# A change to a kernel

A Trainium2 kernel in raw Bass for eight cores. Each change is traced through the code before it is run; then its result is given, and at the end why.

## The inputs

From the reference program:

~~~python
kernel_name = 'mk_adaln_d1_jaxref_r4_1ace7e'
~~~

The reference program's inputs, by name, type and shape, before any split over the cores:

~~~text
L0_attn_hidden_states: float32 [4, 512, 1024]
L0_attn_in_proj_w: float32 [1024, 4096]
L0_attn_conv_w: float32 [2048, 4]
L0_attn_conv_b: float32 [2048]
L0_attn_x_proj_w: float32 [96, 2048]
L0_attn_dt_proj_w: float32 [2048, 64]
L0_attn_dt_bias: float32 [2048]
L0_attn_A_log: float32 [2048, 16]
L0_attn_D_param: float32 [2048]
L0_attn_out_proj_w: float32 [1024, 2048]
L0_attn_dt_ln_w: float32 [64]
L0_attn_B_ln_w: float32 [16]
L0_attn_C_ln_w: float32 [16]
L0_ffn_W_res: float32 [16, 1024]
L0_ffn_W_pre: float32 [4, 1024]
L0_ffn_W_post: float32 [4, 1024]
L0_ffn_H_res_base: float32 [4, 4]
L0_ffn_H_pre_base: float32 [4]
L0_ffn_H_post_base: float32 [4]
L0_ffn_gate: float32 [1]
L0_ffn_W_branch: float32 [256, 256]
L0_c: float32 [4, 1024]
L0_wmod: float32 [1024, 6144]
~~~

## The kernel

This version passes the check below. Parts that the changes do not touch are left out, as marked.

~~~python
from contextlib import ExitStack
import concourse.bass as bass
from concourse import mybir
F32, F32R = mybir.dt.float32, mybir.dt.float32r
ALU = mybir.AluOpType
ACT = mybir.ActivationFunctionType
AX = mybir.AxisListType.X
CORES = 8
P = 128
B, L, H = 4, 512, 1024
DIN, N, K, R = 2048, 16, 4, 64
TM = B * L // CORES
T = 2 * TM
M0 = T - TM
TT, MT = T // P, TM // P
KH, KD = H // P, DIN // P
E = R + 2 * N
S, C = 4, 256
NL = S * S + 2 * S
# ... lines 20 to 24 left out
GK = 4
NG = KD // GK
STEPS = NG * N
HR, VR, UR, BR, WR = 8, 6, 8, 4, 5
HEAD = 4
EXTRA = 2
OTHER_MOD = 8
# ... lines 32 to 46 stand in the diff
class Steps:
    def __init__(self, eng, sem):
        self.eng, self.sem, self.n = eng, sem, 0
    def mark(self, ins):
        ins.then_inc(self.sem, 1)
        self.n += 1
# ... lines 53 to 76 stand in the diff
          w_out, ln_w, averages, w_mod_cols, w_mod, W_logits, bases, gate, W_branch, out):
    b_rows = nc.dram_tensor("b_rows", (N, T), F32).ap()
    with ExitStack() as ctx:
        def sb(name, shape):
            return ctx.enter_context(nc.sbuf_tensor(name, shape, F32))
        with ExitStack() as first:
            def part(name, shape):
                return first.enter_context(nc.sbuf_tensor(name, shape, F32R))
            hT_parts = [part(f"hT_part{i}", [P, KH, T]) for i in range(2)]
            pairs = [part(f"w_parts{i}", [P, 2, H]) for i in range(HEAD - 1)]
            part("x_proj_place", [P, KD // 2, TM])
            pairs.append(part(f"w_parts{HEAD - 1}", [P, 2, H]))
            part("xc_place", [P, HEAD, T])
            pairs += [part(f"w_parts{HEAD + i}", [P, 2, H]) for i in range(EXTRA)]
        u_sb = sb("u_sb", [P, UR, T])
        vy = sb("vy", [P, VR + MT, T])
        hring = sb("hring", [P, HR, T])
        bbc = sb("bbc", [P, BR, T])
        z_sb = sb("z_sb", [P, KD, TM])
        xc_sb = sb("xc_sb", [P, KD, T])
        dt_sb = sb("dt_sb", [P, KD, T])
        tmp = sb("tmp", [P, 6, T])
        zth = sb("zth", [P, GK, TM])
        wring = sb("wring", [P, WR, H])
        hT = sb("hT", [P, KH, T])
        idn = sb("idn", [P, P])
        flags = sb("flags", [P, 2])
        corner = sb("corner", [P, P])
        mod_parts = sb("mod_parts", [P, T])
        ccol = sb("ccol", [P, 2, KH])
        ccb = sb("ccb", [P, KH, 32])
# ... lines 108 to 110 left out
        dtb = sb("dtb", [P, KD])
        alog = sb("alog", [P, KD, N])
        dsc = sb("dsc", [P, KD])
        dpw = sb("dpw", [R, DIN])
        lnw = sb("lnw", [E, 1])
        avg = sb("avg", [E + 1, E])
        nrm = sb("nrm", [E + 1, T])
        ccm = sb("ccm", [P, MT, 2 * N])
# ... lines 119 to 121 left out
        wlg = sb("wlg", [P, KH, NL])
        base = sb("base", [P, NL])
        gcol = sb("gcol", [P, 4])
        wbr = sb("wbr", [P, C // P, C])
        ps = [ctx.enter_context(nc.psum_tensor(f"bank{i}", [P, T], F32)) for i in range(6)]
        pair = ctx.enter_context(nc.psum_tensor("bank_pair", [P, 2, T], F32))
        ps += [pair[:, i] for i in range(2)]
        c_ps = pair[:].rearrange("p a t -> p (a t)")
# ... lines 130 to 136 stand in the diff
            act_own pool_own dve_own corner_done dt_read parts_ready sum_mm hc_ready acc_done y_copied w_high w_split hT_high hT_split""".split()
        s = {n: ctx.enter_context(nc.semaphore(n)) for n in names}
        x4 = vy[:].rearrange("p (q a) t -> p q (a t)", q=TT)
        xn = xc_sb[:, KD // 2:KD].rearrange("p (q a) t -> p q (a t)", q=TT)
        modw = [dt_sb[:, 4 * r:4 * r + 4].rearrange("p (i a) t -> p i (a t)", i=2) for r in range(4)]
# ... lines 142 to 148 stand in the diff
        def vslot(i):
# ... lines 150 to 155 stand in the diff
            return z_sb[:, GK * g:GK * g + GK]
        def wslot(i):
            return wring[:, i % WR]
        def w_parts(kt):
            return pairs[kt if kt < HEAD + EXTRA else (kt - HEAD - EXTRA) % HEAD]
        def skv(i, lo, n):
            return dt_sb[:, 14, lo + i * 64:lo + i * 64 + n]
        x1 = dt_sb[:, 0:4].rearrange("p (q a) t -> p q (a t)", q=MT)
        h2 = dt_sb[:, 4:8].rearrange("p (q a) t -> p q (a t)", q=MT)
        h2T = dt_sb[:, 8:12].rearrange("p a (b t) -> p (a b) t", t=TM)
        prod = dt_sb[:, 12:14]
        preT = dt_sb[:, 12].rearrange("p (q c) -> p q c", q=MT)
        sq_out = hring[:, 0:2].rearrange("p a t -> p (a t)")
        yp = hring[:, 2:6].rearrange("p (q a) t -> p q (a t)", q=MT)
        gated = [t.rearrange("p (i a) t -> p i (a t)", i=S) for t in (vy[:, 0:8], xc_sb[:, 0:8])]
        diag = tmp[:].rearrange("p a (b c) -> p (a b) c", c=P)
        xres = u_sb[:, 0:4].rearrange("p (q a) t -> p q (a t)", q=MT)
        Tb = xc_sb[:, 8, 0:MT * S * S]
# ... lines 174 to 181 left out
        def slot_in(prefix, ring, i):
            return s[f"{prefix}{i % ring}"], 16 * (i // ring + 1)
        @block.sync
        def _(sp):
            early = [(c_bc, c_row.partition_broadcast(P)), (ccol[:, 0], c_cols), (idn[:], ident), (flags[:], carry)]
            for dst, src in early:
                sp.dma_start(dst, src).then_inc(s["early_in"], 16)
# ... lines 189 to 202 left out
            def load_w(i):
                if i >= WR:
                    sp.wait_ge(*used(i - WR))
                if i < W_MOD:
                    src = w_in[i].rearrange("p k c -> p (k c)")
                elif i < W_OUT:
                    src = w_mod[(i - W_MOD) // QUARTERS, (i - W_MOD) % QUARTERS]
                else:
                    src = w_out[i - W_OUT]
                sem, _ = slot_in("w_in", WR, i)
                sp.dma_start(wslot(i), src).then_inc(sem, 16)
            def load_b(step):
                if step >= BR:
                    sp.wait_ge(s["v_ready"], GK // 2 * (step - BR + 1))
                sem, _ = slot_in("b_in", BR, step)
                sp.dma_start(bbc[:, step % BR], b_rows[step % N].partition_broadcast(P)).then_inc(sem, 16)
# ... lines 219 to 227 left out
            for dst, src in conv:
                sp.dma_start(dst, src).then_inc(s["conv_in"], 16)
# ... lines 230 to 235 left out
            for dst, src in later:
                sp.dma_start(dst, src).then_inc(s["later_in"], 16)
# ... lines 238 to 240 left out
            sp.dma_start(b_rows, nrm[R:R + N, :]).then_inc(s["b_st"], 16)
            sp.wait_ge(s["b_st"], 16)
# ... lines 243 to 261 left out
        def _(pe):
            def turn_xn(k):
                if k >= 2:
                    pe.wait_ge(s["hT_done"], k - 1)
                for tt in range(TT):
                    if k == 0:
                        pe.wait_ge(s["xn_done"], tt + 1)
                    mm = pe.transpose(ps[4 + k % 2][:, tt * P:(tt + 1) * P], xn[:, tt, k * P:(k + 1) * P], idn[:])
                mm.then_inc(s["xn_turned"], 1)
            def project_x(kt, k):
# ... lines 272 to 275 left out
                for a, b in PASSES:
                    mm = pe.matmul(ps[kt % 4][:], w_parts(kt)[:, a, k * P:(k + 1) * P], hT_parts[b][:, k, :],
                                   start=(k == 0 and (a, b) == PASSES[0]), stop=(k == KH - 1 and (a, b) == PASSES[-1]))
                if k == KH - 1:
                    mm.then_inc(s["x_proj_done"], 1)
            def ssm(kt):
                pe.wait_ge(s["xc_done"], kt + 1)
                if kt == 0:
                    pe.wait_ge(s["later_in"], 16 * 9)
                mm = pe.matmul(ps[6][0:E, :], xpw[:, kt, :], xc_sb[:, kt, :], start=(kt == 0), stop=(kt == KD - 1))
                if kt == KD - 1:
                    mm.then_inc(s["ssm_done"], 1)
# ... lines 288 to 290 left out
            for k in range(KH):
                if k + 2 < KH:
# ... lines 293 to 295 left out
                    project_x(kt, k)
            for kt in range(HEAD, KD):
                for k in range(KH):
                    project_x(kt, k)
                if kt >= HEAD + 2:
                    ssm(kt - 2)
# ... lines 302 to 342 stand in the diff
                        pe.wait_ge(s["sum_done"], MT * (step - 1 - ON_DVE * N) + tt + 1)
                    for j in range(GK):
                        mm = pe.transpose(ps[4 + tt][:, j * P:(j + 1) * P],
                                          hring[:, (GK * step + j) % HR, M0 + tt * P:M0 + (tt + 1) * P], idn[:])
                    mm.then_inc(s["h_turned"], 1)
            def accumulate(step):
                g, n = divmod(step, N)
# ... lines 350 to 359 stand in the diff
                        pe.wait_ge(s["y_copied"], MT * g + tt + 1)
                    else:
                        pe.wait_ge(s["sum_done"], MT * (N * (g + 1 - ON_DVE) - 1) + tt + 1)
                    for j in range(GK):
# ... lines 364 to 403 stand in the diff
                    pe.wait_ge(s["gate_done"], MT * (kt // GK) + tt + 1)
                    for half in range(2):
                        mm = pe.matmul(ps[2 * tt + half][:], z_sb[:, kt, tt * P:(tt + 1) * P],
                                       wslot(W_OUT + kt)[:, half * 512:(half + 1) * 512], start=(kt == 0), stop=(kt == KD - 1))
                        if kt == KD - 1:
                            mm.then_inc(s["out_mm"], 1)
                if MT - 1 in tiles and kt < KD - 1:
                    mm.then_inc(s["out_used"], 1)
            for step in range(STEPS):
                g, n = divmod(step, N)
                turn_h(step)
                if g and n == GATE_STEP:
                    turn_y(g - 1)
                if 0 < step <= ON_DVE * N:
# ... lines 418 to 429 stand in the diff
            for tt in range(MT):
                for kt in range(KD - GK, KD):
                    project_out(kt, [tt])
            for tt in range(MT):
                pe.wait_ge(s["h2_done"], tt + 1)
                for j in range(2):
                    bank = 4 + j
# ... lines 437 to 440 left out
                    for k in range(4):
                        mm = pe.transpose(ps[bank][:, k * P:(k + 1) * P], h2[:, tt, (4 * j + k) * P:(4 * j + k + 1) * P], idn[:])
                    mm.then_inc(s["h2_turned"], 1)
                for k in range(KH):
                    if k % 4 == 0:
                        pe.wait_ge(s["h2_ev"], 2 * tt + k // 4 + 1)
                    mm = pe.matmul(ps[6 + tt][:, 0:NL], h2T[:, k, tt * P:(tt + 1) * P], wlg[:, k, :],
                                   start=(k == 0), stop=(k == KH - 1))
                mm.then_inc(s["logit_mm"], 1)
            for tt in range(MT):
                pe.wait_ge(s["pre_diag"], tt + 1)
                for b in range(C // P):
                    for j in range(S):
                        mm = pe.matmul(ps[4 + tt][:, b * P:(b + 1) * P], h2[:, tt, j * C + b * P:j * C + (b + 1) * P], diag[:, S * tt + j, :],
                                       start=(j == 0), stop=(j == S - 1))
                mm.then_inc(s["pre_turned"], 1)
            for tt in range(MT):
                pe.wait_ge(s["pre_ev"], tt + 1)
                for j in range(C // P):
                    mm = pe.matmul(ps[2 + tt][:, 0:C], preT[:, tt, j * P:(j + 1) * P], wbr[:, j, :], start=(j == 0), stop=(j == 1))
                mm.then_inc(s["branch_mm"], 1)
            pe.wait_ge(s["x1_done"], MT)
            for i in range(ON_PE):
                for j in range(S):
                    pe.wait_ge(s["mix_diag"], S * i + j + 1)
                    mm = pe.matmul(ps[i][:, 0:C], diag[:, MT * S + S * i + j, :], gated[1][:, i, j * C:(j + 1) * C], start=(j == 0), stop=(j == S - 1))
                mm.then_inc(s["mix_mm"], 1)
        @block.scalar
        def _(act):
            own = Steps(act, s["act_own"])
            act.wait_ge(s["early_in"], 16 * 4)
            act.activation(c_th, c_bc, ACT.Tanh, scale=0.5).then_inc(s["tanh_c"], 1)
            act.activation(ccol[:, 1], ccol[:, 0], ACT.Tanh, scale=0.5).then_inc(s["tanh_c"], 1)
# ... lines 474 to 476 left out
            act.activation(sm[:, 1, :], sm[:, 1, :], ACT.Exp, scale=-0.5).then_inc(s["rstd_ready"], 1)
            act.preload_act_table_set("exp_and_others")
            def high_by_act(kt):
                act.wait_ge(*slot_in("w_in", WR, W_X + kt))
                act.activation(w_parts(kt)[:, 0], wslot(W_X + kt), ACT.Copy).then_inc(s["w_high"], 1)
            for kt in range(HEAD - 1):
                high_by_act(kt)
            def first_tap(kt):
# ... lines 485 to 489 left out
                act.activation(cacc[kt % 2], ps[kt % 4][:], ACT.Identity, bias=cb[:, kt:kt + 1], scale=cw[:, kt, K - 1:K]).then_inc(s["tap_done"], 1)
# ... lines 491 to 493 left out
            for k in range(KH):
                act.wait_ge(s["xn_turned"], k + 1)
                act.wait_ge(s["modc_done"], k + 1)
                act.activation(hT[:, k, :], ps[4 + k % 2][:], ACT.Identity, bias=modc[:, 0, k:k + 1], scale=modc[:, 1, k:k + 1]).then_inc(s["hT_done"], 1)
# ... lines 498 to 500 left out
            act.activation(alog[:], alog[:], ACT.Exp).then_inc(s["rates"], 1)
            act.activation(gcol[:, 1:2], gcol[:, 0:1], ACT.Exp, scale=-1.0).then_inc(s["gate_exp"], 1)
            for kt in range(KD):
                first_tap(kt)
                tanh_x(kt)
            act.preload_act_table_set("natural_log_exp_and_others")
            act.wait_ge(s["ssm_done"], 1)
            act.activation(ssq[0:E, :], ps[6][0:E, :], ACT.Square).then_inc(s["ssq_done"], 1)
# ... lines 509 to 537 stand in the diff
                    act.wait_ge(s["acc_done"], MT * (N * (g + 1) - 1) + tt + 1)
                    act.activation(zth[:, :, tt * P:(tt + 1) * P], ps[2 + tt][:].rearrange("p (j t) -> p j t", j=GK), ACT.Copy).then_inc(s["y_copied"], 1)
# ... lines 540 to 607 stand in the diff
                    weigh_state(step - 1, 0)
                decay(step, 3)
                if 0 < step <= ON_DVE * N:
                    weigh_state(step - 1, 1)
            act.preload_act_table_set("natural_log_exp_and_others")
            for tt in range(MT):
                act.wait_ge(s["var2_ready"], tt + 1)
                own.link(act.activation(sm[:, 1, tt:tt + 1], sm[:, 0, tt:tt + 1], ACT.Ln))
                act.activation(sm[:, 1, tt:tt + 1], sm[:, 1, tt:tt + 1], ACT.Exp, scale=-0.5).then_inc(s["rstd2_ready"], 1)
# ... lines 617 to 620 left out
                for j in range(2):
                    act.wait_ge(s["h2_turned"], 2 * tt + j + 1)
                    act.activation(h2T[:, 4 * j:4 * j + 4, tt * P:(tt + 1) * P], ps[4 + j][:].rearrange("p (k c) -> p k c", c=P), ACT.Copy
                                   ).then_inc(s["h2_ev"], 1)
            requests = [[(rs1, rs0, ACT.Ln, 1.0), (rs1, rs1, ACT.Exp, -0.5)], [(Eb, Pb, ACT.Exp, 1.0)],
# ... lines 626 to 629 left out
            def branch():
# ... lines 631 to 634 left out
                for tt in range(MT):
                    act.wait_ge(s["pre_turned"], tt + 1)
                    act.activation(preT[:, tt], ps[4 + tt][:, 0:C], ACT.Copy).then_inc(s["pre_ev"], 1)
# ... lines 638 to 654 left out
            for i in range(ON_PE * S):
                act.activation(diag[:, MT * S + i, :], idn[:], ACT.Copy, scale=Hall[:, 1, i:i + 1]).then_inc(s["mix_diag"], 1)
        @block.gpsimd
        def _(pool):
            def split_w(kt):
                pool.wait_ge(s["w_high"], kt + 1)
                pool.tensor_tensor(w_parts(kt)[:, 1], wslot(W_X + kt), w_parts(kt)[:, 0].bitcast(F32), ALU.subtract).then_inc(s["w_split"], 1)
            for kt in range(2):
                split_w(kt)
            for k in range(KH):
                pool.wait_ge(s["hT_high"], k + 1)
                pool.tensor_tensor(hT_parts[1][:, k, :], hT[:, k, :], hT_parts[0][:, k, :].bitcast(F32), ALU.subtract).then_inc(s["hT_split"], 1)
# ... lines 667 to 673 left out
            pool.wait_ge(s["silu_c"], 2)
            pool.tensor_copy(ccb[:], ccol[:, 1].rearrange("p (k o) -> p k o", o=1).to_broadcast([P, KH, 32])).then_inc(s["ccb_done"], 1)
            for step in range(STEPS):
                g, n = divmod(step, N)
                pool.wait_ge(*slot_in("b_in", BR, step))
# ... lines 679 to 685 stand in the diff
                    pool.tensor_tensor(vy[:, i % VR:i % VR + 2], u_sb[:, kt % UR:kt % UR + 2], b, ALU.mult).then_inc(s["v_ready"], 1)
            pool.wait_ge(s["gb_ready"], 1)
            pool.wait_ge(s["h2_done"], MT)
            pool.wait_ge(s["ask"], BALANCE_ASK)
            for tt in range(MT):
                for i in range(S):
                    g = rows[:, 3, i * C:(i + 1) * C].rearrange("p (o c) -> p o c", o=1).to_broadcast([P, S, C])
                    pool.tensor_tensor(gated[tt][:, i].rearrange("p (j c) -> p j c", j=S), h2[:, tt].rearrange("p (j c) -> p j c", j=S), g, ALU.mult)
            for tt in range(MT):
                pool.wait_ge(s["y_scaled"], tt + 1)
                pool.tensor_tensor(yp[:, tt], yp[:, tt], rows[:, 3], ALU.mult).then_inc(s["pool_own"], 1)
                pool.wait_ge(s["pool_own"], tt + 1)
                pool.tensor_tensor(x1[:, tt], x1[:, tt], yp[:, tt], ALU.add).then_inc(s["x1_done"], 1)
        @block.vector
        def _(dve):
            own = Steps(dve, s["dve_own"])
            def ts(out_, in_, a, b_, op0, op1=None):
                return dve.tensor_scalar(out_, in_, a, b_, op0, op1) if op1 is not None else dve.tensor_scalar(out_, in_, a, None, op0)
# ... lines 704 to 710 left out
            dve.wait_ge(s["dve_own"], own.n)
            for i in range(4):
                dve.memset(corner[32 * i:32 * i + 1, :], 1.0).then_inc(s["corner_done"], 1)
            dve.wait_ge(s["early_in"], 16 * 4)
            dve.wait_ge(s["tanh_c"], 2)
            dve.scalar_tensor_tensor(c_ps, c_th, 1.0, c_bc, ALU.add, ALU.mult).then_inc(s["silu_c"], 1)
            dve.scalar_tensor_tensor(ccol[:, 1], ccol[:, 1], 1.0, ccol[:, 0], ALU.add, ALU.mult).then_inc(s["silu_c"], 1)
# ... lines 718 to 725 left out
            ts(sm[:, 0, :], mv[:, :, 1], EPS_LN, None, ALU.add).then_inc(s["var_ready"], 1)
            dve.wait_ge(s["rstd_ready"], 1)
            newton(sm[:, 1, :], sm[:, 0, :], sm[:, 2, :])
            for tt in range(TT):
                ts(xn[:, tt], x4[:, tt], mv[:, tt, 0:1], sm[:, 1, tt:tt + 1], ALU.subtract, ALU.mult).then_inc(s["xn_done"], 1)
            def mod_column(k, i):
# ... lines 732 to 735 left out
                else:
                    dve.wait_ge(s["dve_own"], own.n)
                own.mark(dve.scalar_tensor_tensor(junk, modw[k % 4][:, i], 0.5, c_ps, ALU.mult, ALU.mult, accum_out=modc[:, i, k:k + 1]))
                if i == 1:
                    dve.wait_ge(s["dve_own"], own.n)
                    ts(modc[:, 1, k:k + 1], modc[:, 1, k:k + 1], 1.0, None, ALU.add).then_inc(s["modc_done"], 1)
            def high_w(kt):
                dve.wait_ge(*slot_in("w_in", WR, W_X + kt))
                if kt == HEAD + EXTRA - 1:
                    dve.wait_ge(s["xn_turned"], KH)
                if kt >= HEAD + EXTRA:
                    dve.wait_ge(s["x_proj_done"], kt - (HEAD + EXTRA if kt < 2 * HEAD + EXTRA else HEAD) + 1)
                dve.tensor_copy(w_parts(kt)[:, 0], wslot(W_X + kt)).then_inc(s["w_high"], 1)
            def cut_tail(k):
                dve.wait_ge(s["hT_done"], k + 1)
                ts(hT[:, k, M0 - K + 1:M0], hT[:, k, M0 - K + 1:M0], flags[:, 0:1], None, ALU.mult).then_inc(s["tail_cut"], 1)
                dve.wait_ge(s["tail_cut"], k + 1)
                dve.tensor_copy(hT_parts[0][:, k, :], hT[:, k, :]).then_inc(s["hT_high"], 1)
# ... lines 754 to 764 left out
            ts(cw[:], cw[:], 0.5, None, ALU.mult).then_inc(s["conv_w_ready"], 1)
            ts(cb[:], cb[:], 0.5, None, ALU.mult).then_inc(s["conv_w_ready"], 1)
# ... lines 767 to 771 left out
            own.link(ts(gcol[:, 3:4], gcol[:, 2:3], -1.0, 1.0, ALU.mult, ALU.add))
            for kt in range(KD):
                if kt < HEAD:
                    high_w(HEAD + EXTRA + kt)
                elif HEAD + EXTRA <= kt < KD - HEAD:
                    high_w(HEAD + kt)
                for q in range(1, K):
                    if q == 1:
                        dve.wait_ge(s["tap_done"], kt + 1)
                    else:
                        dve.wait_ge(s["dve_own"], own.n)
                    ins = dve.scalar_tensor_tensor(cacc[kt % 2][:, q:T], ps[kt % 4][:, 0:T - q], cw[:, kt, K - 1 - q:K - q],
                                                   cacc[kt % 2][:, q:T], ALU.mult, ALU.add)
                    if q < K - 1:
                        own.mark(ins)
                    else:
                        ins.then_inc(s["conv_done"], 1)
                dve.wait_ge(s["tanh_done"], kt + 1)
# ... lines 790 to 814 stand in the diff
                    dve.wait_ge(s["v_ready"], i // 2 + 1)
                dve.wait_ge(s["da_ready"], i + 1)
                if i >= HR:
                    dve.wait_ge(s["h_turned"], MT * ((i - HR) // GK + 1))
                dve.tensor_tensor_scan(hring[:, i % HR], ps[6 + i % 2][:], vslot(i), 0.0, ALU.mult, ALU.add).then_inc(s["scan_done"], 1)
# ... lines 820 to 827 stand in the diff
                else:
                    ins = dve.scalar_tensor_tensor(ysum(tt), ps[4 + tt][:], c, ysum(tt), ALU.mult, ALU.add)
                ins.then_inc(s["sum_done"], 1)
            def silu_z(g):
                dve.wait_ge(s["tanh_z"], g + 1)
                dve.scalar_tensor_tensor(zgroup(g), zth[:], 1.0, zgroup(g), ALU.add, ALU.mult).then_inc(s["z_silu"], 1)
            def skip(g, tt):
                dve.wait_ge(s["z_silu"], g + 1)
                dve.wait_ge(s["y_turned"], MT * g + tt + 1)
                bank = y_bank(g, tt)
                for j in range(GK):
                    kt = GK * g + j
                    dve.scalar_tensor_tensor(zth[:, j, tt * P:(tt + 1) * P], xc_sb[:, kt, M0 + tt * P:M0 + (tt + 1) * P], dsc[:, kt:kt + 1],
                                             bank[:, j * P:(j + 1) * P], ALU.mult, ALU.add).then_inc(s["gate_read"], 1)
            def gate_sums(g, tt):
                cols = slice(tt * P, (tt + 1) * P)
                dve.wait_ge(s["gate_read"], GK * (MT * g + tt + 1))
                zg = zgroup(g)[:, :, cols]
                dve.scalar_tensor_tensor(zg, zth[:, :, cols], 0.5, zg, ALU.mult, ALU.mult).then_inc(s["gate_done"], 1)
            def floor_row(r, sign, part, done):
# ... lines 848 to 853 stand in the diff
                if part == 1:
                    own.mark(dve.scalar_tensor_tensor(g, g, -1.0, g, ALU.mult, ALU.max))
                elif part == 2:
# ... lines 857 to 877 stand in the diff
                if step > ON_DVE * N:
                    add_state(step - 1, 0)
                scan(GK * step + 2)
                if step > ON_DVE * N:
                    add_state(step - 1, 1)
                scan(GK * step + 3)
# ... lines 884 to 894 stand in the diff
                    floor_row(0, signs[0], n - FLOOR_STEP, "ga_ready")
                if g == NG - 1 and FLOOR_STEP + 4 <= n < FLOOR_STEP + 8:
                    floor_row(3, signs[1], n - FLOOR_STEP - 4, "gb_ready")
            for tt in range(MT):
                add_state(STEPS - 1, tt)
            for tt in range(MT):
                skip(NG - 1, tt)
                gate_sums(NG - 1, tt)
            dve.wait_ge(s["xres_in"], 16)
            dve.wait_ge(s["ga_ready"], 1)
            for tt in range(MT):
                for half in range(2):
                    cols = slice(512 * half, 512 * half + 512)
                    dve.wait_ge(s["out_mm"], 2 * tt + half + 1)
                    own.link(dve.tensor_tensor(prod[:, half], ps[2 * tt + half][:], rows[:, 0, cols], ALU.mult))
                    own.link(dve.tensor_tensor(x1[:, tt, cols], prod[:, half], xres[:, tt, cols], ALU.add))
                    ins = dve.bn_stats(st[:, tt, half, :], x1[:, tt, cols])
                own.link(ins)
                own.link(dve.bn_aggr(mv[:, tt, :], st[:, tt].rearrange("p a b -> p (a b)")))
                ts(sm[:, 0, tt:tt + 1], mv[:, tt, 1:2], EPS_LN, None, ALU.add).then_inc(s["var2_ready"], 1)
# ... lines 915 to 917 left out
                dve.scalar_tensor_tensor(h2[:, tt], h2[:, tt], sm[:, 1, tt:tt + 1], rows[:, 1], ALU.mult, ALU.add).then_inc(s["h2_done"], 1)
# ... lines 919 to 941 left out
            dve.wait_ge(s["dve_own"], own.n)
# ... lines 943 to 946 left out
            dve.wait_ge(s["dve_own"], own.n)
# ... lines 948 to 971 left out
            def balance(last):
# ... lines 973 to 978 left out
                for k, step in enumerate(steps):
                    for a in range(2):
                        dve.wait_ge(s["dve_own"], own.n - 1)
# ... lines 982 to 996 left out
            ts(Hall[:, :, 0:S * S:S + 1], Hall[:, :, 0:S * S:S + 1], gcol[:, 3:4], None, ALU.add).then_inc(s["ask"], 1)
# ... lines 998 to 1000 left out
            for j in range(S):
                for tt, i in here:
                    if j:
                        dve.wait_ge(s["dve_own"], own.n - len(here) + 1)
                    m = x1[:, tt, i * C:(i + 1) * C]
                    own.mark(dve.scalar_tensor_tensor(m, gated[tt][:, i, j * C:(j + 1) * C], Hall[:, tt, S * i + j:S * i + j + 1], m, ALU.mult, ALU.add))
            for i in range(ON_PE):
                m = x1[:, 1, i * C:(i + 1) * C]
                dve.wait_ge(s["mix_mm"], i + 1)
                dve.tensor_tensor(m, ps[i][:, 0:C], m, ALU.add).then_inc(s["out_ready"], 1)
def kernel(**inputs):
# ... lines 1012 to 1020 left out
    for lo, hi in ((0, R), (R, R + N), (R + N, E)):
# ... lines 1022 to 1048 left out
    for core in range(CORES):
        b, half = divmod(core, halves)
        tokens = att["hidden_states"][b].reshape(halves, TM, H)
        own = {
            "x": np.concatenate([tokens[0], tokens[half]]).reshape(TT, P, H),
            "carry": np.tile(np.array([[1.0, 0.0] if half else [0.0, RESET]], np.float32), (P, 1)),
            "c_row": a["L0_c"][b],
            "c_cols": a["L0_c"][b].reshape(KH, P).T,
        }
        own = {k: np.ascontiguousarray(v) for k, v in own.items()}
# ... lines 1059 to 1065 left out
~~~

## The check

Each version is built for the chip and then run in the instruction-level simulator with its race detector on. The run must end, and the outputs must be finite and agree with the reference within bounds. A version can fail by a data race, a semaphore race, a deadlock, NaN or inf, wrong values, a read of memory that it has not written, or a refusal by the build. The simulator fills memory that was never written with NaN and refuses most reads of bytes that still belong to an earlier tile.

## Change 1, to the kernel above

~~~diff
--- before.py
+++ after.py
@@ -32,15 +32,17 @@
 QUARTERS = 4
 W_X, W_Z, W_MOD, W_OUT = 0, KD, 2 * KD, 2 * KD + OTHER_MOD * QUARTERS
 W_ALL = W_OUT + KD
-DT_GAP = 3
-DT_LAG = 4
+RAW_STEPS = (2, 4, 6, 8, 10, 12, 14, 16, 18, 20, 22, 24)
+SOFTPLUS_STEPS = (11, 19, 34)
 GATE_STEP = 1
 ON_DVE = NG - 1
-Z_FIRST = 4
-MOD_STEP, MOD_GAP = 26, 2
+Z_FIRST, Z_HEAD = 4, 2
+MOD_STEP, MOD_GAP = 25, 3
 TANH_STEP, SILU_STEP = 12, 15
 FLOOR_STEP = 4
-OUT_STEP = 2
+OUT_STEP = 4
+MOD_LAG = 3
+WS = 3
 PASSES = ((0, 0), (0, 1), (1, 0))
 ON_PE = 3
 BALANCE_ASK = 7
@@ -53,24 +55,23 @@
     def link(self, ins):
         self.mark(ins)
         self.eng.wait_ge(self.sem, self.n)
-def z_halves(step):
+def z_units(step):
     kt, half = divmod(step - 1 + 2 * Z_FIRST, 2)
-    return [(kt, half)] if Z_FIRST <= kt < KD else []
+    return [kt] if Z_FIRST <= kt < KD and half == 0 else []
 def part_units(step):
     m, i = divmod(step - MOD_STEP, MOD_GAP)
     return [m] if 0 <= m < OTHER_MOD and i == 0 else []
 def sum_units(step):
-    return part_units(step - 1)
-def log_units(step):
-    return [(kt, part) for part in range(3) for kt in dt_units(step - 2 - part)]
+    return part_units(step - MOD_GAP)
 def dt_units(step):
-    g, n = divmod(step, N)
-    return [GK * (g + 1) + n // DT_GAP] if g + 1 < NG and n % DT_GAP == 0 and n < DT_GAP * GK else []
+    return [GK + RAW_STEPS.index(step)] if step in RAW_STEPS else []
+def softplus_units(step):
+    return [1 + SOFTPLUS_STEPS.index(step)] if step in SOFTPLUS_STEPS else []
 def out_units(step):
     g, n = divmod(step, N)
     return [n - OUT_STEP] if g == NG - 1 and OUT_STEP <= n < OUT_STEP + KD - GK else []
 def loads_used(step):
-    z = sum(half for i in range(step) for _, half in z_halves(i))
+    z = sum(len(z_units(i)) for i in range(step))
     mod = sum(len(part_units(i)) for i in range(step))
     return W_Z + Z_FIRST + z + mod * QUARTERS + sum(len(out_units(i)) for i in range(step))
 def build(nc, x, ident, carry, c_row, c_cols, w_in, conv_w, conv_b, x_proj, dt_proj, dt_bias, A_log, D_param,
@@ -130,7 +131,7 @@
         names = """early_in conv_in later_in x_in0 x_in1 x_in2 x_in3 modw_in0 modw_in1 modw_in2 modw_in3 w_in0 w_in1 w_in2
             w_in3 w_in4 out_used tanh_c silu_c rates gate_exp var_ready rstd_ready xn_done xn_turned hT_done modc_done
             tail_cut x_proj_done tap_done conv_done tanh_done xc_done ssm_done ssq_done ms_done rstd_rms nrm_done
-            b_st c_turned c_done dt_mm l_ready dt_done u_done dt_ready b_in0 b_in1 b_in2 b_in3 da_ready v_ready
+            b_st c_turned c_done dt_mm dt_done u_done dt_ready b_in0 b_in1 b_in2 b_in3 da_ready v_ready
             scan_done h_turned sum_done z_mm z_ev mod_mm mod_ev conv_w_ready tanh_z z_silu y_turned gate_read gate_done out_mm
             xres_in ga_ready gb_ready var2_ready rstd2_ready h2_done ssq2_done h2_turned h2_ev logit_mm logit_ev ask answer
             pre_diag pre_turned pre_ev branch_mm y_scaled x1_done mix_diag mix_mm out_ready out_st ccb_done
@@ -142,7 +143,6 @@
         c_bc, c_th, junk = (tmp[:, 2 * i:2 * i + 2].rearrange("p a t -> p (a t)") for i in range(3))
         signs = [tmp[:, 2 * i:2 * i + 2].rearrange("p a t -> p (a t)") for i in range(2)]
         cacc, cth = [tmp[:, i] for i in range(2)], [tmp[:, 2 + i] for i in range(2)]
-        e_, e1_, l_ = ([tmp[:, 2 * k + i] for i in range(2)] for k in range(3))
         rows = hT[:].rearrange("p (r a) t -> p r (a t)", r=4)
         xpw = z_sb[:, 0:KD * E // TM].rearrange("p a t -> p (a t)").rearrange("p (k e) -> p k e", e=E)
         ssq = tmp[0:E + 1, 4]
@@ -150,6 +150,8 @@
             return vy[:, i % VR]
         def ysum(tt):
             return vy[:, VR + tt]
+        def weighed(step, tt):
+            return tmp[:, MT * (step % WS) + tt]
         def y_bank(g, tt):
             return ps[2 + tt if g < ON_DVE else 4 + tt]
         def zgroup(g):
@@ -302,41 +304,47 @@
                 else:
                     ssm(2 * (kt - HEAD))
                     ssm(2 * (kt - HEAD) + 1)
-            for kt in range(KD - 2, KD):
-                ssm(kt)
-            def early_z(kt):
-                pe.wait_ge(*slot_in("w_in", WR, W_Z + kt))
-                if kt >= 2:
-                    pe.wait_ge(s["z_ev"], kt - 1)
-                for k in range(KH):
-                    mm = pe.matmul(ps[2 + kt % 2][:, 0:TM], wslot(W_Z + kt)[:, k * P:(k + 1) * P], hT[:, k, M0:T],
+            ssm(KD - 2)
+            def z_bank(kt):
+                return ps[4 + kt if kt < Z_HEAD else kt - Z_HEAD]
+            def early_z(kt, lo, hi):
+                if lo == 0:
+                    pe.wait_ge(*slot_in("w_in", WR, W_Z + kt))
+                    if kt >= Z_HEAD:
+                        pe.wait_ge(s["dt_read"], kt - Z_HEAD + 1)
+                for k in range(lo, hi):
+                    mm = pe.matmul(z_bank(kt)[:, 0:TM], wslot(W_Z + kt)[:, k * P:(k + 1) * P], hT[:, k, M0:T],
                                    start=(k == 0), stop=(k == KH - 1))
-                mm.then_inc(s["z_mm"], 1)
+                if hi == KH:
+                    mm.then_inc(s["z_mm"], 1)
             def dt_product(kt):
-                if kt >= 2:
-                    pe.wait_ge(s["dt_read"], kt - 1 if kt < GK else kt)
                 if kt == GK:
-                    pe.wait_ge(s["dt_read"], GK)
-                pe.matmul(ps[kt % 2 if kt < GK else 0][:], dpw[:, kt * P:(kt + 1) * P], nrm[0:R, :], start=True, stop=True).then_inc(s["dt_mm"], 1)
+                    pe.wait_ge(s["z_ev"], Z_HEAD + 1)
+                if kt >= GK:
+                    pe.wait_ge(s["dt_read"], kt)
+                pe.matmul(ps[kt if kt < GK else 0][:], dpw[:, kt * P:(kt + 1) * P], nrm[0:R, :], start=True, stop=True).then_inc(s["dt_mm"], 1)
+            early_z(0, 0, 6)
+            ssm(KD - 1)
+            early_z(0, 6, KH)
             pe.wait_ge(s["ssq_done"], 1)
             pe.matmul(ps[7][0:E, :], avg[:], ssq, start=True, stop=True).then_inc(s["ms_done"], 1)
+            early_z(1, 0, 5)
             pe.wait_ge(s["nrm_done"], 1)
             dt_product(0)
             for tt in range(MT):
-                mm = pe.transpose(ps[5][:, tt * 2 * N:(tt + 1) * 2 * N], nrm[R:E, M0 + tt * P:M0 + (tt + 1) * P], idn[R:E, R:E])
+                mm = pe.transpose(ps[7][:, tt * 2 * N:(tt + 1) * 2 * N], nrm[R:E, M0 + tt * P:M0 + (tt + 1) * P], idn[R:E, R:E])
             mm.then_inc(s["c_turned"], 1)
-            dt_product(1)
-            early_z(0)
-            for kt in range(2, GK):
+            for kt in range(1, GK):
                 dt_product(kt)
-                early_z(kt - 1)
-            early_z(3)
+            early_z(1, 5, KH)
+            for kt in range(Z_HEAD, Z_FIRST):
+                early_z(kt, 0, KH)
             def turn_h(step):
                 pe.wait_ge(s["scan_done"], GK * (step + 1))
                 g, n = divmod(step, N)
                 for tt in range(MT):
-                    if step == 0 and tt == 1:
-                        pe.wait_ge(s["c_done"], 1)
+                    if step == 0:
+                        pe.wait_ge(s["z_ev"], tt + 1)
                     if 0 < step <= ON_DVE * N:
                         pe.wait_ge(s["hc_ready"], MT * (step - 1) + tt + 1)
                     elif step:
@@ -350,10 +358,10 @@
                 for tt in range(MT):
                     pe.wait_ge(s["hc_ready"], MT * step + tt + 1)
                     if step == 0:
-                        pe.wait_ge(s["z_ev"], Z_FIRST)
+                        pe.wait_ge(s["dt_read"], GK)
                     elif n == 0:
                         pe.wait_ge(s["gate_read"], GK * (MT * (g - 1) + tt + 1))
-                    pe.matmul(ps[2 + tt][:], idn[:], ysum(tt), start=(n == 0), stop=(n == N - 1)).then_inc(s["acc_done"], 1)
+                    pe.matmul(ps[2 + tt][:], idn[:], weighed(step, tt), start=(n == 0), stop=(n == N - 1)).then_inc(s["acc_done"], 1)
             def turn_y(g):
                 for tt in range(MT):
                     if g < ON_DVE:
@@ -364,40 +372,38 @@
                         y = zth[:, j, tt * P:(tt + 1) * P] if g < ON_DVE else ysum(tt)[:, j * P:(j + 1) * P]
                         mm = pe.transpose(y_bank(g, tt)[:, j * P:(j + 1) * P], y, idn[:])
                     mm.then_inc(s["y_turned"], 1)
-            def project_z(kt, half):
-                if half == 0:
-                    pe.wait_ge(*slot_in("w_in", WR, W_Z + kt))
-                    pe.wait_ge(s["z_ev"], kt)
-                    if kt == Z_FIRST:
-                        pe.wait_ge(s["dt_read"], GK)
-                for k in range(half * KH // 2, (half + 1) * KH // 2):
+            def project_z(kt):
+                pe.wait_ge(*slot_in("w_in", WR, W_Z + kt))
+                pe.wait_ge(s["z_ev"], kt)
+                for k in range(KH):
                     mm = pe.matmul(ps[1][:, 0:TM], wslot(W_Z + kt)[:, k * P:(k + 1) * P], hT[:, k, M0:T],
                                    start=(k == 0), stop=(k == KH - 1))
-                if half == 1:
-                    mm.then_inc(s["z_mm"], 1)
+                mm.then_inc(s["z_mm"], 1)
             def mod_part(m):
-                if m == 0:
+                if m < 2:
                     pe.wait_ge(s["ccb_done"], 1)
                     pe.wait_ge(s["z_ev"], KD)
+                    if m:
+                        pe.wait_ge(s["dt_read"], KD)
                 else:
-                    pe.wait_ge(s["mod_ev"], m)
+                    pe.wait_ge(s["mod_ev"], m - 1)
                 for i in range(QUARTERS):
                     pe.wait_ge(*slot_in("w_in", WR, W_MOD + QUARTERS * m + i))
                 for a in range(KH // QUARTERS):
                     for i in range(QUARTERS):
                         k = i * (KH // QUARTERS) + a
-                        mm = pe.matmul(ps[1][32 * i:32 * i + 32, :], ccb[:, k, :], wslot(W_MOD + QUARTERS * m + i)[:, a * 512:(a + 1) * 512],
+                        mm = pe.matmul(ps[1 - m % 2][32 * i:32 * i + 32, :], ccb[:, k, :], wslot(W_MOD + QUARTERS * m + i)[:, a * 512:(a + 1) * 512],
                                        start=(a == 0), stop=(a == KH // QUARTERS - 1))
                 mm.then_inc(s["mod_mm"], 1)
             def mod_sum(m):
                 if m == 0:
                     pe.wait_ge(s["corner_done"], 4)
                 pe.wait_ge(s["parts_ready"], m + 1)
-                pe.matmul(ps[1][:], corner[:], mod_parts[:], start=True, stop=True).then_inc(s["sum_mm"], 1)
+                pe.matmul(ps[1 - m % 2][:], corner[:], mod_parts[:], start=True, stop=True).then_inc(s["sum_mm"], 1)
             def project_out(kt, tiles):
                 pe.wait_ge(*slot_in("w_in", WR, W_OUT + kt))
                 if kt == 0:
-                    pe.wait_ge(s["dt_done"], KD)
+                    pe.wait_ge(s["dt_read"], KD)
                     pe.wait_ge(s["z_ev"], KD)
                     pe.wait_ge(s["mod_ev"], OTHER_MOD)
                 for tt in tiles:
@@ -418,12 +424,12 @@
                     accumulate(step - 1)
                 for kt in dt_units(step):
                     dt_product(kt)
-                for kt, half in z_halves(step):
-                    project_z(kt, half)
+                for kt in z_units(step):
+                    project_z(kt)
+                for m in sum_units(step):
+                    mod_sum(m)
                 for m in part_units(step):
                     mod_part(m)
-                for m in sum_units(step):
-                    mod_sum(m)
                 for kt in out_units(step):
                     project_out(kt, range(MT))
             turn_y(NG - 1)
@@ -509,29 +515,26 @@
             act.wait_ge(s["ms_done"], 1)
             own.link(act.activation(ssq[0:E, :], ps[7][0:E, :], ACT.Ln))
             act.activation(ssq[0:E, :], ssq[0:E, :], ACT.Exp, scale=-0.5).then_inc(s["rstd_rms"], 1)
-            def log_part(kt, part):
-                i = kt % 2
-                src = ps[kt % 2 if kt < GK else 0]
-                if part == 0:
-                    act.wait_ge(s["dt_mm"], kt + 1)
-                    if kt >= 2:
-                        act.wait_ge(s["dt_done"], kt - 1)
-                    own.mark(act.activation(e_[i], src[:], ACT.Abs, bias=dtb[:, kt:kt + 1]))
-                    act.activation(dt_sb[:, kt], src[:], ACT.Relu, bias=dtb[:, kt:kt + 1]).then_inc(s["dt_read"], 1)
-                elif part == 1:
-                    act.wait_ge(s["act_own"], own.n)
-                    own.link(act.activation(e_[i], e_[i], ACT.Exp, scale=-1.0))
-                    own.mark(act.activation(e1_[i], e_[i], ACT.Identity, bias=1.0))
-                else:
-                    act.wait_ge(s["act_own"], own.n)
-                    act.activation(l_[i], e1_[i], ACT.Ln).then_inc(s["l_ready"], 1)
+            act.preload_act_table_set("softplus")
+            def first_softplus(kt):
+                act.wait_ge(s["dt_mm"], kt + 1)
+                act.activation(dt_sb[:, kt], ps[kt][:], ACT.Softplus, bias=dtb[:, kt:kt + 1]).then_inc(s["dt_read"], 1)
+            def take_dt(kt):
+                act.wait_ge(s["dt_mm"], kt + 1)
+                act.activation(dt_sb[:, kt], ps[0][:], ACT.Identity, bias=dtb[:, kt:kt + 1]).then_inc(s["dt_read"], 1)
+            def softplus(g):
+                dts = dt_sb[:, GK * g:GK * g + GK]
+                act.preload_act_table_set("softplus")
+                act.wait_ge(s["dt_read"], GK * (g + 1))
+                act.activation(dts, dts, ACT.Softplus).then_inc(s["dt_done"], 1)
+                act.preload_act_table_set("exp_and_others")
             def copy_z(kt):
                 act.wait_ge(s["z_mm"], kt + 1)
-                bank = 2 + kt % 2 if kt < Z_FIRST else 1
+                bank = (4 + kt if kt < Z_HEAD else kt - Z_HEAD) if kt < Z_FIRST else 1
                 act.activation(z_sb[:, kt], ps[bank][:, 0:TM], ACT.Copy).then_inc(s["z_ev"], 1)
             def take_parts(m):
                 act.wait_ge(s["mod_mm"], m + 1)
-                act.activation(mod_parts[:], ps[1][:], ACT.Copy).then_inc(s["parts_ready"], 1)
+                act.activation(mod_parts[:], ps[1 - m % 2][:], ACT.Copy).then_inc(s["parts_ready"], 1)
             def copy_y(g):
                 act.wait_ge(s["z_silu"], g + 1)
                 for tt in range(MT):
@@ -540,68 +543,58 @@
             def weigh_state(step, tt):
                 n = step % N
                 act.wait_ge(s["h_turned"], MT * step + tt + 1)
-                if step:
-                    act.wait_ge(s["acc_done"], MT * (step - 1) + tt + 1)
-                act.activation(ysum(tt), ps[4 + tt][:], ACT.Copy, scale=ccm[:, tt, N + n:N + n + 1]).then_inc(s["hc_ready"], 1)
+                if step >= WS:
+                    act.wait_ge(s["acc_done"], MT * (step - WS) + tt + 1)
+                act.activation(weighed(step, tt), ps[4 + tt][:], ACT.Copy, scale=ccm[:, tt, N + n:N + n + 1]).then_inc(s["hc_ready"], 1)
             def copy_mod(m):
                 act.wait_ge(s["sum_mm"], m + 1)
                 if m == 0:
                     act.wait_ge(s["z_mm"], KD)
-                act.activation(rows[:, m // 2, (m % 2) * 512:(m % 2 + 1) * 512], ps[1][:], ACT.Identity,
+                act.activation(rows[:, m // 2, (m % 2) * 512:(m % 2 + 1) * 512], ps[1 - m % 2][:], ACT.Identity,
                                bias=1.0 if m // 2 == 2 else 0.0, scale=0.5).then_inc(s["mod_ev"], 1)
             def decay(step, j):
                 g, n = divmod(step, N)
                 i, kt = GK * step + j, GK * g + j
                 if n == 0:
                     act.wait_ge(s["dt_ready"], kt + 1)
+                if i == 1:
+                    act.wait_ge(s["c_done"], 1)
                 if i >= 2:
                     act.wait_ge(s["scan_done"], i - 1)
                 act.activation(ps[6 + i % 2][:], dt_sb[:, kt, :], ACT.Exp, scale=alog[:, kt, n:n + 1]).then_inc(s["da_ready"], 1)
             def tanh_of_z(g):
-                if g < NG - 1:
-                    act.preload_act_table_set("exp_and_others")
                 if g:
                     act.wait_ge(s["gate_done"], MT * g)
                 act.activation(zth[:], zgroup(g), ACT.Tanh, scale=0.5).then_inc(s["tanh_z"], 1)
-            for kt in range(2):
-                for part in range(3):
-                    log_part(kt, part)
-                if kt == 0:
+            for kt in range(GK):
+                first_softplus(kt)
+                if kt == 1:
                     act.wait_ge(s["c_turned"], 1)
-                    act.activation(ccm[:], ps[5][:, 0:MT * 2 * N].rearrange("p (q c) -> p q c", q=MT), ACT.Copy).then_inc(s["c_done"], 1)
-            copy_z(0)
+                    act.activation(ccm[:], ps[7][:, 0:MT * 2 * N].rearrange("p (q c) -> p q c", q=MT), ACT.Copy).then_inc(s["c_done"], 1)
+            act.preload_act_table_set("exp_and_others")
             for step in range(STEPS):
                 g, n = divmod(step, N)
-                logs = log_units(step)
+                for group in softplus_units(step):
+                    softplus(group)
                 decay(step, 0)
                 if step == 0:
-                    for part in range(3):
-                        log_part(2, part)
+                    copy_z(0)
                     copy_z(1)
                 if g and n == GATE_STEP + 1:
                     copy_y(g - 1)
                 if n == TANH_STEP + 1:
                     tanh_of_z(g)
-                for kt, part in logs:
-                    if part == 0 and kt % GK == 0 and g:
-                        act.preload_act_table_set("natural_log_exp_and_others")
-                    if part != 1:
-                        log_part(kt, part)
-                for m in part_units(step - 2):
+                for m in part_units(step - MOD_LAG):
                     take_parts(m)
+                for kt in dt_units(step - 2):
+                    take_dt(kt)
                 decay(step, 1)
-                if step == 0:
-                    for part in range(3):
-                        log_part(3, part)
-                    copy_z(2)
-                    copy_z(3)
-                for kt, part in logs:
-                    if part == 1:
-                        log_part(kt, part)
-                for kt, half in z_halves(step - 2):
-                    if half:
+                if step == 1:
+                    for kt in range(Z_HEAD, Z_FIRST):
                         copy_z(kt)
-                for m in sum_units(step - 2):
+                for kt in z_units(step - 2):
+                    copy_z(kt)
+                for m in sum_units(step - MOD_LAG):
                     copy_mod(m)
                 decay(step, 2)
                 if 0 < step <= ON_DVE * N:
@@ -679,7 +672,7 @@
                 for j in range(0, GK, 2):
                     i, kt = GK * step + j, GK * g + j
                     if n == 0:
-                        pool.wait_ge(s["u_done"], kt + 2)
+                        pool.wait_ge(s["u_done"], kt // 2 + 1)
                     if i >= VR:
                         pool.wait_ge(s["scan_done"], i - VR + 2)
                     b = bbc[:, step % BR].rearrange("p (o t) -> p o t", o=1).to_broadcast([P, 2, T])
@@ -790,25 +783,17 @@
                 dve.scalar_tensor_tensor(xc_sb[:, kt], cth[kt % 2], 1.0, cacc[kt % 2], ALU.add, ALU.mult).then_inc(s["xc_done"], 1)
             dve.wait_ge(s["rstd_rms"], 1)
             dve.scalar_tensor_tensor(nrm[0:E, :], ps[6][0:E, :], lnw[:], ssq[0:E, :], ALU.mult, ALU.mult).then_inc(s["nrm_done"], 1)
-            def softplus(kt, part):
-                i = kt % 2
-                if part == 0:
-                    dve.wait_ge(s["l_ready"], kt + 1)
-                    own.mark(dve.scalar_tensor_tensor(e1_[i], e1_[i], 1.0, e_[i], ALU.subtract, ALU.subtract))
-                elif part == 1:
-                    dve.wait_ge(s["dve_own"], own.n)
-                    own.mark(dve.tensor_tensor(l_[i], l_[i], e1_[i], ALU.subtract))
+            def make_u(kt):
+                if kt < GK:
+                    dve.wait_ge(s["dt_read"], kt + 2)
                 else:
-                    dve.wait_ge(s["dve_own"], own.n)
-                    dve.tensor_tensor(dt_sb[:, kt], dt_sb[:, kt], l_[i], ALU.add).then_inc(s["dt_done"], 1)
-            def make_u(kt):
-                dve.wait_ge(s["dt_done"], kt + 1)
+                    dve.wait_ge(s["dt_done"], kt // GK)
                 if kt >= UR:
                     dve.wait_ge(s["v_ready"], GK // 2 * N * (kt // GK - 1))
-                dve.tensor_tensor(u_sb[:, kt % UR], dt_sb[:, kt], xc_sb[:, kt], ALU.mult).then_inc(s["u_done"], 1)
+                dve.tensor_tensor(u_sb[:, kt % UR:kt % UR + 2], dt_sb[:, kt:kt + 2], xc_sb[:, kt:kt + 2], ALU.mult).then_inc(s["u_done"], 1)
             def reset_state(kt):
-                dve.wait_ge(s["u_done"], kt + 1)
-                ts(dt_sb[:, kt, M0:M0 + 1], dt_sb[:, kt, M0:M0 + 1], flags[:, 1:2], None, ALU.add).then_inc(s["dt_ready"], 1)
+                dve.wait_ge(s["u_done"], kt // 2 + 1)
+                ts(dt_sb[:, kt:kt + 2, M0:M0 + 1], dt_sb[:, kt:kt + 2, M0:M0 + 1], flags[:, 1:2], None, ALU.add).then_inc(s["dt_ready"], 2)
             def scan(i):
                 step = i // GK
                 if i % 2 == 0:
@@ -820,8 +805,6 @@
             def add_state(step, tt):
                 g, n = divmod(step, N)
                 dve.wait_ge(s["h_turned"], MT * step + tt + 1)
-                if n == 0:
-                    dve.wait_ge(s["acc_done"], MT * (step - 1) + tt + 1)
                 c = ccm[:, tt, N + n:N + n + 1]
                 if n == 0:
                     ins = ts(ysum(tt), ps[4 + tt][:], c, None, ALU.mult)
@@ -848,6 +831,7 @@
                 g = rows[:, r]
                 if part == 0:
                     dve.wait_ge(s["mod_ev"], 2 * r + 2)
+                    dve.wait_ge(s["acc_done"], MT * ON_DVE * N)
                     own.mark(ts(sign, g, 0.0, 2.0, ALU.is_ge, ALU.mult))
                     return
                 dve.wait_ge(s["dve_own"], own.n)
@@ -857,21 +841,19 @@
                     own.mark(ts(g, g, G_MIN, None, ALU.max))
                 else:
                     dve.scalar_tensor_tensor(g, sign, -1.0, g, ALU.add, ALU.mult).then_inc(s[done], 1)
-            def time_step(kt):
-                for part in range(3):
-                    softplus(kt, part)
-                make_u(kt)
-                reset_state(kt)
-            time_step(0)
-            time_step(1)
+            def time_steps(g):
+                for kt in range(GK * g, GK * g + GK, 2):
+                    make_u(kt)
+                for kt in range(GK * g, GK * g + GK, 2):
+                    reset_state(kt)
+            make_u(0)
+            reset_state(0)
+            make_u(2)
+            reset_state(2)
             for step in range(STEPS):
                 g, n = divmod(step, N)
                 scan(GK * step)
-                if step == 0:
-                    time_step(2)
                 scan(GK * step + 1)
-                if step == 0:
-                    time_step(3)
                 if g and n == GATE_STEP + 1:
                     for tt in range(MT):
                         skip(g - 1, tt)
@@ -884,11 +866,8 @@
                 if g and n == GATE_STEP + 2:
                     for tt in range(MT):
                         gate_sums(g - 1, tt)
-                for kt in dt_units(step - DT_LAG):
-                    for part in range(3):
-                        softplus(kt, part)
-                    make_u(kt)
-                    reset_state(kt)
+                for group in softplus_units(step):
+                    time_steps(group)
                 if n == SILU_STEP:
                     silu_z(g)
                 if g == NG - 1 and FLOOR_STEP <= n < FLOOR_STEP + 4:
~~~

### Trace

1. The diff in order.
- Constants: `RAW_STEPS`, `SOFTPLUS_STEPS`, `Z_HEAD=2`, `MOD_STEP, MOD_GAP = 25, 3`, `OUT_STEP=4`, `MOD_LAG=3`, `WS=3`.
- Schedules: `z_units`, `sum_units`, `dt_units`, `softplus_units`, `loads_used`.
- `l_ready` and the views `e_, e1_, l_` go; `weighed` takes tmp slots.
- PE prologue: z 0,1 in banks 4,5, z 2,3 in banks 0,1, raw dt 0..3 in banks 0..3, C transposes in bank 7.
- PE loop: `turn_h`, `accumulate`, `project_z`, `mod_part`, `mod_sum`, `project_out` waits and banks.
- ACT: Softplus activations, `take_dt`, `weigh_state`, `copy_z`, `take_parts`, `copy_mod`.
- Pool: `u_done` counts pairs. DVE: paired `make_u` and `reset_state`, `add_state` without one wait, `floor_row` with one more.

2. Constants: KD=16, KH=8, GK=4, STEPS=64, MT=2, ON_DVE=3. `z_units` gives kt 4..15 at steps 1,3,..,23. dt 4..15 come at steps 2,4,..,24. Mod parts 0..7 come at 25,28,..,46, sums at 28..49. Out columns 0..11 come at 52..63, and the tail adds 12..15. Every unit is covered once.

3. Prologue banks. Does `early_z(0, 0, 6)` overwrite live data? Bank 4 last held xn transposes, read by ACT for hT. PE has already consumed hT_parts derived from that hT. The accumulation in bank 4 is interrupted by `ssm(KD - 1)` in bank 6, and that in bank 5 by banks 7 and 0..3. The Trainium skill's PSUM page clears written bits per bank and quadrant, so groups in different banks do not disturb each other.

4. dt 0..3 write banks 0..3 after `nrm_done`. DVE signals that after all 16 convolutions, so the x-projection banks have been read. `early_z(2)` on bank 0 waits dt_read 1 and `early_z(3)` on bank 1 waits dt_read 2, matching `first_softplus(0)` and `(1)`.

5. Bank 7: ACT's Ln reads the mean squares before `rstd_rms`; the C transposes come after `nrm_done`. ACT copies to `ccm`, then `decay` with i=1 waits `c_done` before writing bank 7. Bank 6 was read by DVE before nrm_done, so `decay` with i=0 is ordered by `dt_ready`.

6. `copy_z(0)` writes z_sb slot 0, which holds xpw. It waits z_mm 1, issued after `ssm(KD - 1)`; the skill's TensorE page says matmuls complete in program order. Closed.

7. Step 0: `turn_h(0)` needs scans 0..3 and z_ev 1, 2. ACT runs decay 0, copies z 0 and 1, then decay 1..3. No cycle. Step 1: ACT copies z 2,3 before `decay(1, 2)`; PE's `project_z(4)` on bank 1 waits z_ev 4. `dt_product(4)` on bank 0 at step 2 waits z_ev 3 and dt_read 4.

8. Middle: `dt_product(5)` at step 4 waits dt_read 5, supplied by `take_dt(4)` at ACT step 4, needing dt_mm 5 from PE step 2. `project_z(5)` at step 3 waits z_ev 5 from ACT step 3. Last: dt 15 is made at 24 and taken at 26; z 15 at 23 and copied at 25.

9. `softplus(1)` at ACT step 11 needs dt_read 8, whose last increment is at step 10. Groups 2 and 3 need 12 (step 18) and 16 (step 26) and run at 19 and 34. The in-place activation is preceded by the completion wait on its producers. DVE waits dt_done 1, 2, 3 for kt//4. Group 1's decays begin at step 16, after DVE's work at 11.

10. Pairing: `make_u(0)` needs dt_read 2, `make_u(2)` needs 4. u_done is 1 after kt 0 and 8 after kt 14, equal to `kt // 2 + 1`. u_sb reuse at kt=8 waits v_ready 32, all of group 0; kt=12 waits 64. `reset_state` waits for that pair's read and then adds 2 to dt_ready, so `kt + 1` holds for both members.

11. `.then_inc(s["dt_ready"], 2)` is a compute increment of 2. The skill's overview lists compute increments as 1. Is that a refusal? The printed API takes a value, and no printed check rejects 2; doubt remains. `ACT.Softplus` and the set named "softplus" are also new; the skill's set table does not list that name and is an excerpt. These stay as build risks.

12. Table order: exp_and_others follows every Softplus, so decays and Tanh have their set. Copy and Identity are filler functions. The removed preload in `tanh_of_z` is therefore not missed.

13. `weighed`: slots 2*(step%3)+tt cover tmp 0..5. `weigh_state(3)` waits acc_done 1 and 2, the readers of step 0. Before that, tmp 0..3 are conv buffers and tmp 4 is ssq; h_turned follows scans that follow all those DVE reads, and the avg matmul precedes the transposes on PE. `accumulate(0)` waits dt_read 4, freeing banks 2 and 3.

14. ysum is now touched only by group 3. `add_state(48)` writes it first with n=0, so dropping its acc_done wait is sound. DVE's signs on tmp 0..3 wait acc_done 96 = 2*48, met at PE step 48, before DVE step 52.

15. Mod: part 0 uses bank 1 after z_ev 16; part 1 uses bank 0 after dt_read 16. Part 2 at step 31 waits mod_ev 1, from `copy_mod(0)` at ACT step 31, sum made at 28. Is mod_parts overwritten early? `take_parts(1)` waits mod_mm 2; `mod_part(1)` follows `mod_sum(0)` on PE, so the read is finished. Part 7: 46, sum 49, copy 52; `project_out(0)` at PE step 52 waits mod_ev 8, and that copy precedes `decay(52, 2)`.

16. Banks 2,3 at `project_out(0)`: `turn_y(2)` is read by `skip(2)` at DVE step 50, before the scans that `turn_h(52)` needs.

17. Group boundary: `accumulate(16)` at PE step 17 waits gate_read 4 from DVE's skip at step 18. That needs scans 72, 73, decay 72, 73 and copy_y at ACT step 18. scan 72 waits h_turned 34, i.e. step 16. ACT step 17 `weigh_state(16)` waits acc_done of step 13. No compute cycle.

18. `project_z(12)` is queued behind that accumulate at step 17, and `loads_used(18)` now counts it. If the loader waited on it before fetching b row 18, a cycle would close; the loader loop is left out, so it decides nothing. The early need for z weights 0 and 1 also depends on unprinted load lines.

19. Forecast: the riskiest new access is the mod_parts and tmp ring reuse, closed by `mod_mm` after `mod_sum` and by `acc_done` at lag WS. No printed line gives a failure. What is left is refusal of Softplus or the increment of 2, and a hang through the unseen loader. A pass is expected.

Verdict before the run: it passes the check (chance of passing: 75 in 100).

### Result

The version passed the check. It also gave the right result on a Trainium2 chip.

## Why change 1 passed

A near version failed with a data race:

~~~text
PsumBankConflict: PSUM bank conflict (core 0): PE WRITE(bank0) and the earlier Activation READ(bank0) both use PSUM bank 0, partitions 0-31, and nothing orders them: the earlier instruction is Activation instruction #246 and engine PE is only synchronized with Activation instructions through #244.
Prior Instruction I-2916 : ACT Activation wait:S[dt_mm]>=16 out=[dt.float32@dt_sb_set+7680:[[8192, 128], [1, 512]]] in=[dt.float32@bank0_set:[[512, 128], [1, 512]], dt.float32@dtb_set+15:[[16, 128], [1, 1]], 1, 0] func=ActivationFunctionType.Identity  update:S[dt_read]++1
[cut]
~~~

From that version to this one (the hunks that bear on the fault; 5 others are left out):

~~~diff
--- before.py
+++ after.py
@@ -390,5 +393,5 @@
                     for i in range(QUARTERS):
                         k = i * (KH // QUARTERS) + a
-                        mm = pe.matmul(ps[m % 2][32 * i:32 * i + 32, :], ccb[:, k, :], wslot(W_MOD + QUARTERS * m + i)[:, a * 512:(a + 1) * 512],
+                        mm = pe.matmul(ps[1 - m % 2][32 * i:32 * i + 32, :], ccb[:, k, :], wslot(W_MOD + QUARTERS * m + i)[:, a * 512:(a + 1) * 512],
                                        start=(a == 0), stop=(a == KH // QUARTERS - 1))
                 mm.then_inc(s["mod_mm"], 1)
@@ -397,5 +400,5 @@
                     pe.wait_ge(s["corner_done"], 4)
                 pe.wait_ge(s["parts_ready"], m + 1)
-                pe.matmul(ps[m % 2][:], corner[:], mod_parts[:], start=True, stop=True).then_inc(s["sum_mm"], 1)
+                pe.matmul(ps[1 - m % 2][:], corner[:], mod_parts[:], start=True, stop=True).then_inc(s["sum_mm"], 1)
             def project_out(kt, tiles):
                 pe.wait_ge(*slot_in("w_in", WR, W_OUT + kt))
@@ -532,5 +535,5 @@
             def take_parts(m):
                 act.wait_ge(s["mod_mm"], m + 1)
-                act.activation(mod_parts[:], ps[m % 2][:], ACT.Copy).then_inc(s["parts_ready"], 1)
+                act.activation(mod_parts[:], ps[1 - m % 2][:], ACT.Copy).then_inc(s["parts_ready"], 1)
             def copy_y(g):
                 act.wait_ge(s["z_silu"], g + 1)
@@ -541,12 +544,12 @@
                 n = step % N
                 act.wait_ge(s["h_turned"], MT * step + tt + 1)
-                if step:
-                    act.wait_ge(s["acc_done"], MT * (step - 1) + tt + 1)
-                act.activation(ysum(tt), ps[4 + tt][:], ACT.Copy, scale=ccm[:, tt, N + n:N + n + 1]).then_inc(s["hc_ready"], 1)
+                if step >= WS:
+                    act.wait_ge(s["acc_done"], MT * (step - WS) + tt + 1)
+                act.activation(weighed(step, tt), ps[4 + tt][:], ACT.Copy, scale=ccm[:, tt, N + n:N + n + 1]).then_inc(s["hc_ready"], 1)
             def copy_mod(m):
                 act.wait_ge(s["sum_mm"], m + 1)
                 if m == 0:
                     act.wait_ge(s["z_mm"], KD)
-                act.activation(rows[:, m // 2, (m % 2) * 512:(m % 2 + 1) * 512], ps[m % 2][:], ACT.Identity,
+                act.activation(rows[:, m // 2, (m % 2) * 512:(m % 2 + 1) * 512], ps[1 - m % 2][:], ACT.Identity,
                                bias=1.0 if m // 2 == 2 else 0.0, scale=0.5).then_inc(s["mod_ev"], 1)
             def decay(step, j):
~~~

The easiest place to break was PSUM bank 0, which raw dt products and mod parts now share. ACT's `take_dt(15)` reads bank 0 at its step 26; PE issues mod part 0 at step 25, before anything printed makes it wait for that read. This version puts part 0 on bank 1 through `ps[1 - m % 2]`, where `pe.wait_ge(s["z_ev"], KD)` covers the last z copy. Part 1 takes bank 0 at step 28, behind `if m:` and `pe.wait_ge(s["dt_read"], KD)`.

The near version wrote `ps[m % 2]`, so part 0 hit bank 0. Its message names ACT's Identity read of bank 0 into `dt_sb`, bias `dtb_set+15`, waiting `dt_mm` 16: that is `take_dt(15)`. PE knew of Activation work only through #244, not #246. The PE instruction is not named in the cut message; it is likely a matmul of `mod_part(0)`. The rule comes from the message and from the PSUM page: two engines on one bank and quadrant must be ordered.

The same step also moved the weighed states to the three-deep `tmp` ring, guarded by `acc_done` at lag `WS` and by `floor_row`'s wait for 96. Those hunks do not touch the reported pair.

The trace in hindsight. The forecast was right. Step 15 decided it: part 0 on bank 1 after `z_ev` 16, part 1 on bank 0 after `dt_read` 16. It closed the very pair that the near version left open, though step 19 ranked mod_parts and the tmp ring as riskier than this bank swap. Steps 11 and 18 left doubts: the pass settles that Softplus, its table set and the increment of 2 are accepted by the build, and that the loader order in the left-out lines does not hang. Step 18 rested on those lines, and the pass shows only that they suffice.

To carry over. When two rotating uses share PSUM banks, check for each use's first trip that its wait names the last reader of that very bank; swapping the parity can pair the guard with the other bank.
